# A change to a kernel

A Trainium2 kernel in raw Bass. Each change is traced through the code before it is run; then its result is given, and at the end why.

## The inputs

The reference program's inputs, by name, type and shape:

~~~text
x: float32 [4, 256, 256]
ctx_512: float32 [4, 256, 64]
L0_attn_Wq: float32 [256, 256]
L0_attn_Wk: float32 [256, 64]
L0_attn_Wv: float32 [256, 64]
L0_attn_Wo: float32 [256, 256]
L0_xattn_Wq: float32 [256, 256]
L0_xattn_Wkv_expand: float32 [512, 64]
L0_xattn_Wout: float32 [256, 256]
L0_ffn_gate_w: float32 [8, 256]
L0_ffn_w_gate: float32 [8, 256, 176]
L0_ffn_w_up: float32 [8, 256, 176]
L0_ffn_w_down: float32 [8, 176, 256]
L0_ffn_sw_gate: float32 [256, 176]
L0_ffn_sw_up: float32 [256, 176]
L0_ffn_sw_down: float32 [176, 256]
~~~

## The kernel

This version passes the check below. Parts that the changes do not touch are left out, as marked.

~~~python
from contextlib import ExitStack
import concourse.bass as bass
from concourse import mybir
ALU = mybir.AluOpType
ACT = mybir.ActivationFunctionType
F32 = mybir.dt.float32
BF16 = mybir.dt.bfloat16
I32 = mybir.dt.int32
U32 = mybir.dt.uint32
AX = mybir.AxisListType
P = 128
B, S, E = 4, 256, 256
T = B * S
NT = T // P
KC = E // P
H1, G1, D1 = 32, 8, 8
H2, D2, LAT = 16, 16, 64
HG = 4
NX, F = 8, 176
FT = (NX + 1) * F
FC = (FT + P - 1) // P
FCR = NX * F // P
FL = FT - (FC - 1) * P
DOWN_CUT = FC // 2
PARTS = 3
Q_PART = (0, 1, 2, 0, 1, 0)
K_PART = (0, 0, 0, 1, 1, 2)
STACK = len(Q_PART)
ROWS = STACK * 16
EPS = 1e-5
RSQRT_GUESS = 0x5F3759DF
NEWTON = 3
NBANK = 8
NPLACE = 3
N_WEIGHTS = 6
LAG_Q2 = 12
MISC = NBANK - 1
VBANK = 6
GROUPS = [(0, b, g) for b in range(B) for g in range(G1)] + [(1, b, g) for b in range(B) for g in range(H2 // HG)]
PER = (G1, H2 // HG)
DH = (D1, D2)
NK = (G1, H2)
NH = (H1, H2)
class Timeline:
    def __init__(self):
        self.pass1, self.pass2 = {}, {}
        self.items = {}
        self.chain = {}
        self.afterwards = {}
        for b in range(1, B):
            s = PER[0] * (b - 1) + 1
            for i, kind in enumerate(("q1", "k1", "v1")):
                self.add(s + i, 1, (kind, b))
            self.slow_split(s + 1, "q1", b)
            self.fast_split(s + 1, "k1", b)
            self.hook(s + 3, "stack_first", b)
        for b in range(B):
            s = PER[0] * b + 5
            self.add(s, 1, ("k2", b))
            self.slow_split(s + 1, "k2", b)
            self.add(s + 1, 1, ("v2", b))
        for i in range(N_WEIGHTS):
            self.hook(PER[0] + 3 + 2 * i, "weights", i)
        ready = {(0, b): 0 for b in range(B)}
        p1 = p2 = -1
        n = 0
        while n < len(GROUPS):
            a, b, _ = GROUPS[n]
            for i in range(PER[a]):
                p1 = max(p1 + 1, ready[a, b])
                self.pass1[p1] = n + i
            self.add(p1 + 1, 1, ("neg", a, b))
            self.hook(p1 + 1, "negmax", a, b)
            p2 = max(p2, p1 + 2)
            for i in range(PER[a]):
                p2 = p2 + 1
                self.pass2[p2] = n + i
                if i % HG == HG - 1:
                    self.hook(p2 + 1, "put", n + i - HG + 1)
            s = p2 + 1
            i = B * a + b + NPLACE
            if B <= i < 2 * B:
                self.hook(s, "stack_k2", i - B)
            self.hook(s + 1, "fetch", a, b)
            self.late(s + 3, "scale", a, b)
            self.add(s + 4, 1, ("out", a, b))
            self.late(s + 4, "stats", a + 1, b)
            self.hook(s + 5, "newton", a + 1, b)
            self.late(s + 6, "norm", a + 1, b)
            self.add(s + 7, 1, ("turn", a + 1, b))
            self.add(s + 8, 1, ("q2" if a == 0 else "router", b))
            if a == 0:
                self.fast_split(s + 8, "q2", b)
                ready[1, b] = s + LAG_Q2
            else:
                self.late(s + 8, "gates_a", b)
                self.late(s + 9, "gates_b", b)
                self.add(s + 10, 1, ("gates", b))
            n += PER[a]
        self.attn_steps = p2 + 2
        self.moe0 = self.attn_steps
        self.steps = self.moe0 + 2 * FC + 1
    def slow_split(self, s, *piece):
        self.hook(s, "rest", *piece)
        self.hook(s, "middle", *piece)
        self.hook(s + 1, "split", *piece)
        self.hook(s + 1, "store", *piece)
    def fast_split(self, s, *piece):
        self.late(s, "split", *piece)
        self.hook(s + 1, "store", *piece)
    def late(self, s, *what):
        self.afterwards.setdefault(s, []).append(what)
    def hook(self, s, *what):
        self.chain.setdefault(s, []).append(what)
    def add(self, s, slot, what):
        self.items.setdefault((s, slot), []).append(what)
def rsqrt_steps(eng, link, y, v, t, done=None):
    for k in range(NEWTON):
        link(eng.tensor_tensor(t, y, y, ALU.mult))
        link(eng.tensor_tensor(t, t, v, ALU.mult))
        link(eng.tensor_scalar(t, t, -0.5, 1.5, ALU.mult, ALU.add))
        last = eng.tensor_tensor(y, y, t, ALU.mult)
        if done is None or k < NEWTON - 1:
            link(last)
        else:
            last.then_inc(done, 1)
def decoder_kernel(nc, x, w_first, w_small, w_latent, w_up, w_down, w_down_last, out):
    line = Timeline()
    with ExitStack() as stack:
        def sb(name, shape, dt=F32):
            return stack.enter_context(nc.sbuf_tensor(name, shape, dt))
        def sem(name):
            return stack.enter_context(nc.semaphore(name))
        def sems(name, n):
            return [sem(f"{name}{i}") for i in range(n)]
        def scratch(name, shape, dt):
            return nc.dram_tensor(name, shape, dt, kind="Internal").ap()
        q_dram = [scratch(f"q_parts{a}", (PARTS, E, T), BF16) for a in range(2)]
        k_dram = [scratch(f"k_parts{a}", (STACK, NK[a] * DH[a], T), BF16) for a in range(2)]
        o_dram = [scratch(f"o_raw{a}", (B, DH[a] + 1, NH[a], S), F32) for a in range(2)]
        ps = stack.enter_context(nc.psum_tensor("ps", [P, NBANK, 512], F32))
        psb = ps[:, :, :].bitcast(BF16)
        res = sb("res", [P, NT, E])
        xnT = sb("xnT", [P, KC, T])
        stats = sb("stats", [P, 4, 2, 6])
        mean_var = sb("mean_var", [P, 4, 2, 2])
        var_eps = sb("var_eps", [P, 4, 2])
        rstd = sb("rstd", [P, 4, 2])
        newton = sb("newton", [P, 4, 2])
        w_small_s = sb("w_small_s", [P, KC, 3 * E + NX])
        wo_s = [w_small_s[:, :, 0:E], w_small_s[:, :, 2 * E:3 * E]]
        wq2 = w_small_s[:, :, E:2 * E]
        gate_T = w_small_s[:, :, 3 * E:3 * E + NX]
        up_s = sb("up_s", [P, 2, KC, FT])
        down = sb("down", [P, FC, E])
        NQKV = E + 2 * G1 * D1
        shared = sb("shared", [P, 5 * 512])
        wqkv = shared[:, 0:KC * NQKV].rearrange("p (c n) -> p c n", c=KC)
        latent = shared[0:LAT, KC * NQKV:KC * NQKV + T + 2 * E]
        wkv2 = latent[:, 0:2 * E]
        ctx_T = latent[:, 2 * E:2 * E + T]
        silu = shared[:, 0:2 * 512].rearrange("p (c n) -> p c n", c=2)
        hidden = shared[:, 2 * 512:4 * 512].rearrange("p (c n) -> p c n", c=2)
        mid = shared[:, 4 * 512:5 * 512]
        ident = sb("ident", [P, P])
        identb = sb("identb", [P, P], BF16)
        mask = sb("mask", [P, P], BF16)
        ones = sb("ones", [PARTS, S], BF16)
        select = sb("select", [PARTS * NX, NX * F], BF16)
        number = sb("number", [P, NX])
        q_stack = sb("q_stack", [ROWS + PARTS, H1, NPLACE, S], BF16)
        k_stack = sb("k_stack", [ROWS + PARTS, H2, NPLACE, S], BF16)
        NPB = 2
        exact = sb("exact", [P, NPB, KC, S])
        parts = sb("parts", [P, NPB, PARTS, KC, S], BF16)
        v_s = [sb("v0", [P, NT, G1 * (D1 + 1) + 32]), sb("v1", [P, NT, H2 * (D2 + 1) + 32])]
        v_head = [v_s[a][:, :, 0:(G1, H2)[a] * (DH[a] + 1)].rearrange("p t (h d) -> p t h d", d=DH[a] + 1)
                  for a in range(2)]
        rowmax = sb("rowmax", [P, 2, 2 * H1])
        neg_rest = sb("neg_rest", [P, 2, 2 * H1])
        neg_parts = sb("neg_parts", [P, 2, PARTS, 2 * H1], BF16)
        neg_T = sb("neg_T", [H1, 2, PARTS, S], BF16)
        probs = sb("probs", [P, 2, 3, 512])
        xn_first = probs[:, :, :, :].rearrange("p a b c -> p (a b c)")[:, 0:B * 2 * E]\
            .rearrange("p (b h e) -> p b h e", b=B, h=2)
        xn = sb("xn", [P, 2, E])
        NRAW = 2 * HG
        o_raw = sb("o_raw", [P, NRAW, S])
        o_T = sb("o_T", [P, KC, S])
        r_T = sb("r_T", [P, S])
        logits = sb("logits", [P, 2, NX])
        shifted = sb("shifted", [P, 2, NX])
        expd = sb("expd", [P, 2, NX])
        prob = sb("prob", [P, 2, NX])
        small = sb("small", [P, 4, 2])
        top = sb("top", [P, 2, 8])
        top_at = sb("top_at", [P, 2, 8], U32)
        top_w = sb("top_w", [P, 2, 2])
        top_f = sb("top_f", [P, 2, 2])
        gate0 = sb("gate0", [P, 2, NX])
        gate1 = sb("gate1", [P, 2, NX])
        gate_parts = sb("gate_parts", [P, 2, PARTS, NX], BF16)
        gates_T = sb("gates_T", [PARTS * NX, T], BF16)
        s_x = sems("x_loaded", B)
        s_wqkv = sem("wqkv_loaded")
        s_small = sem("small_weights_loaded")
        s_latent = sem("latent_loaded")
        s_moe = sem("expert_weights_loaded")
        s_ones = sem("ones_rows_stored")
        s_kzero = sem("k_rows_zeroed")
        s_qzero = sem("q_rows_zeroed")
        s_sel = sem("select_copied")
        s_ident = sem("identity_made")
        s_mask = sem("mask_made")
        s_onesrow = sem("ones_made")
        s_const = sem("constants_made")
        s_xn = sem("xn_done")
        s_mm = sem("item_in_psum")
        s_item = sem("item_copied_out")
        s_split = [sem("split_by_vector"), sem("split_by_pool")]
        s_rest = sem("rest_of_piece")
        s_middle = sem("middle_of_piece")
        s_stats = sem("variance_and_guess")
        s_rstd = sem("rstd_done")
        s_parts_out = sems("parts_stored", NPB)
        s_qst = [sems("q0_stacked", B), sems("q1_stacked", B)]
        s_kst = [sems("k0_stacked", B), sems("k1_stacked", B)]
        s_p1 = sem("scores_for_max")
        s_max = sem("maxima_done")
        s_neg = sem("negmax_parts")
        s_nst = [sems("neg0_stacked", B), sems("neg1_stacked", B)]
        s_p2 = sem("scores_for_exp")
        s_exp = sem("exp_done")
        s_keep = sem("masked")
        s_pv = sem("pv_done")
        s_raw = sem("o_raw_copied")
        s_put = sems("o_raw_stored", len(GROUPS) // HG)
        s_vones = sem("v_ones_set")
        s_oT = sem("o_T_loaded")
# ... lines 240 to 254 left out
        def linker(eng, s):
            count = [0]
            def link(ins, n=1):
                count[0] += n
                ins.then_inc(s, n)
                eng.wait_ge(s, count[0])
                return ins
            return link
        first = [("turn", 0, 0), ("q1", 0), ("k1", 0), ("v1", 0)] + [("turn", 0, b) for b in range(1, B)]
        later = []
        for s in range(line.steps):
            later += line.items.get((s, 0), []) + line.items.get((s, 1), [])
        number_of = {it: k for k, it in enumerate(first + later)}
        def by_pool(piece):
            return piece[0] == "k2" or (piece[0] == "q1" and piece[1] > 0)
        pieces = [it for it in first + later if it[0] in ("q1", "k1", "q2", "k2")]
        piece_of = {p: i for i, p in enumerate(pieces)}
        splitter = [1 if by_pool(p) else 0 for p in pieces]
        split_no = [splitter[:i + 1].count(splitter[i]) for i in range(len(pieces))]
        n_stores = {"q1": KC, "q2": KC, "k1": PARTS, "k2": PARTS * KC}
        def stores_until(i):
            return sum(n_stores[pieces[k][0]] for k in range(i % NPB, i + 1, NPB))
        def chains(kind):
            found = [w[1:] for s in range(line.steps) for w in line.chain.get(s, []) + line.afterwards.get(s, [])
                     if w[0] == kind]
            return {w: i for i, w in enumerate(found)}
        order = {k: chains(k) for k in ("negmax", "scale", "gates_a", "gates_b")}
        norm_of = {(0, b): b for b in range(B)} | {w: B + i for w, i in chains("norm").items()}
        NORM_ORDER = {k: ab for ab, k in norm_of.items()}
        last_group = {GROUPS[n][:2]: n for n in range(len(GROUPS))}
        def head_slots(n):
            a, _, g = GROUPS[n]
            return slice(g, H1, G1) if a == 0 else slice(HG * g, HG * g + HG)
        def place_of(a, b):
            return (B * a + b) % NPLACE
        block = stack.enter_context(nc.Block())
        @block.sync
        def _(sp):
            def load_x(b):
                sp.dma_start(res[:, 2 * b:2 * b + 2, :], x[b].rearrange("(h p) e -> p h e", p=P)).then_inc(s_x[b], 16)
            load_x(0)
            sp.dma_start(wqkv[:, :, :], w_first).then_inc(s_wqkv, 16)
            for b in range(1, B):
                load_x(b)
            sp.dma_start(latent[:, :], w_latent).then_inc(s_latent, 16)
            sp.dma_start(w_small_s[:, :, :], w_small).then_inc(s_small, 16)
            sp.wait_ge(s_onesrow, 1)
            for place in range(NPLACE):
                sp.dma_start(k_stack[ROWS:ROWS + PARTS, :, place, :],
                             ones[:, None, :].to_broadcast([PARTS, H2, S])).then_inc(s_ones, 16)
            def store_parts(piece):
                kind, b = piece
                i = piece_of[piece]
                a = 0 if kind in ("q1", "k1") else 1
                dram = (q_dram if kind[0] == "q" else k_dram)[a]
                rows = min(P, dram.shape[1])
                buf = i % NPB
                sp.wait_ge(s_split[splitter[i]], split_no[i])
                for c in range(dram.shape[1] // rows):
                    dst = dram[:, rows * c:rows * c + rows, b * S:b * S + S].rearrange("j r t -> r j t")
                    if kind[0] == "q":
                        sp.dma_start(dst, parts[:, buf, :, c, :]).then_inc(s_parts_out[buf], 16)
                        continue
                    for part in range(PARTS):
                        slots = [j for j in range(STACK) if K_PART[j] == part]
                        sp.dma_start(dst[:, slots[0]:slots[-1] + 1, :],
                                     parts[0:rows, buf, part, c, :][:, None, :].to_broadcast([rows, len(slots), S]))\
                          .then_inc(s_parts_out[buf], 16)
            def stored(piece):
                i = piece_of[piece]
                sp.wait_ge(s_parts_out[i % NPB], 16 * stores_until(i))
            def place_free(a, b):
                i = B * a + b - NPLACE
                if i >= 0:
                    sp.wait_ge(s_p2, 2 * last_group[i // B, i % B] + 2)
            def load_q(a, b):
                d = DH[a]
                tok = slice(b * S, b * S + S)
                r = 0
                for n in range(PARTS, 0, -1):
                    sp.dma_start(q_stack[r:r + n * d, 0:NH[a], place_of(a, b), :],
                                 q_dram[a][0:n, :, tok].rearrange("j (d h) t -> (j d) h t", d=d))\
                      .then_inc(s_qst[a][b], 16)
                    r += n * d
            def load_k(a, b):
                d = DH[a]
                sp.dma_start(k_stack[0:STACK * d, 0:NK[a], place_of(a, b), :],
                             k_dram[a][:, :, b * S:b * S + S].rearrange("j (d h) t -> (j d) h t", d=d))\
                  .then_inc(s_kst[a][b], 16)
            def stack_first(b):
                stored(("q1", b))
                place_free(0, b)
                sp.wait_ge(s_qzero, min(b + 1, NPLACE))
                load_q(0, b)
                stored(("k1", b))
                sp.wait_ge(s_kzero, 1)
                load_k(0, b)
            store_parts(("q1", 0))
            store_parts(("k1", 0))
            stack_first(0)
            for s in range(line.steps):
                for what, *arg in line.chain.get(s, []):
                    if what == "store":
                        store_parts(tuple(arg))
                        if arg[0] == "q2":
                            b = arg[1]
                            stored(("q2", b))
                            place_free(1, b)
                            load_q(1, b)
                    if what == "weights":
                        i, = arg
                        if i < 2 * KC:
                            w, c = divmod(i, KC)
                            sp.dma_start(up_s[:, w, c, :], w_up[:, w, c, :]).then_inc(s_moe, 16)
                        elif i < 2 * KC + 1:
                            sp.dma_start(down[:, 0:DOWN_CUT, :], w_down[:, 0:DOWN_CUT, :]).then_inc(s_moe, 16)
                            sp.wait_ge(s_const, 1)
                            for p in range(1, PARTS):
                                sp.dma_start(select[NX * p:NX * p + NX, :], select[0:NX, :]).then_inc(s_sel, 16)
                        else:
                            sp.dma_start(down[:, DOWN_CUT:FC - 1, :], w_down[:, DOWN_CUT:FC - 1, :])\
                              .then_inc(s_moe, 16)
# ... lines 377 to 394 left out
                    if what == "negmax":
                        a, b = arg
                        i = order["negmax"][a, b]
                        sp.wait_ge(s_item, number_of["neg", a, b] + 1)
                        for p in range(PARTS):
                            sp.dma_start(q_stack[ROWS + p:ROWS + p + 1, 0:NH[a], place_of(a, b), :],
                                         neg_T[0:NH[a], i % 2, p, :]).then_inc(s_nst[a][b], 16)
                    if what == "fetch":
                        a, b = arg
                        i = order["scale"][a, b]
                        d = DH[a]
                        for n0 in range(last_group[a, b] + 1 - PER[a], last_group[a, b], HG):
                            sp.wait_ge(s_put[n0 // HG], 16 * HG)
                        if i >= 1:
                            sp.wait_ge(s_scaled, i)
                            sp.wait_ge(s_mm, number_of["out", (i - 1) // B, (i - 1) % B] + 1)
                        sp.dma_start(r_T[:, :], o_dram[a][b, d:d + 1].to_broadcast([d // KC, NH[a], S]))\
                          .then_inc(s_rT, 16)
                        sp.dma_start(o_T[:, :, :], o_dram[a][b, 0:d].rearrange("(c d) h t -> (d h) c t", c=KC))\
                          .then_inc(s_oT, 16)
                if s in (line.moe0 + FC, line.moe0 + 2 * FC):
                    hf = 0 if s == line.moe0 + FC else 1
                    for k in range(2):
                        sp.wait_ge(s_y, 2 * hf + k + 1)
# ... lines 419 to 421 left out
        def piece_views(piece):
            i = piece_of[piece]
            rows, chunks = (G1 * D1, 1) if piece[0] == "k1" else (P, KC)
            return exact[0:rows, i % NPB, 0:chunks, :], *(parts[0:rows, i % NPB, j, 0:chunks, :]
                                                          for j in range(PARTS))
        def split(eng, link, piece):
            r, hi, mid_, lo = piece_views(piece)
            eng.wait_ge(s_item, number_of[piece] + 1)
            link(eng.tensor_tensor(r, r, hi, ALU.subtract))
            link(eng.tensor_copy(mid_, r))
            eng.tensor_tensor(lo, r, mid_, ALU.subtract).then_inc(s_split[0], 1)
        @block.gpsimd
        def _(pool):
            link = linker(pool, seq_p)
            link(pool.memset(ident[:, :], 0.0))
            pool.affine_select(out=ident[:, :], in_=ident[:, :], compare_op=ALU.not_equal, fill=1.0, base=0,
                               pattern=[[-1, P]], channel_multiplier=1).then_inc(s_ident, 1)
            pool.memset(ones[:, :], 1.0).then_inc(s_onesrow, 1)
            pool.memset(v_s[0][:, :, :], 1.0).then_inc(s_vones, 1)
            pool.memset(k_stack[0:ROWS, 0:G1, :, :].bitcast(U32), 0).then_inc(s_kzero, 1)
            pool.memset(q_stack[0:ROWS, :, 0, :].bitcast(U32), 0).then_inc(s_qzero, 1)
            pool.wait_ge(s_ident, 1)
            pool.tensor_copy(identb[:, :], ident[:, :])
            link(pool.memset(mask[:, :], 0.0))
            pool.affine_select(out=mask[:, :], in_=mask[:, :], compare_op=ALU.is_ge, fill=-1e30, base=0,
                               pattern=[[-1, P]], channel_multiplier=1).then_inc(s_mask, 1)
            for place in range(1, NPLACE):
                pool.memset(q_stack[0:ROWS, :, place, :].bitcast(U32), 0).then_inc(s_qzero, 1)
            pool.memset(v_s[1][:, :, :], 1.0).then_inc(s_vones, 1)
            for e in range(NX):
                pool.memset(number[:, e:e + 1], float(e))
            link(pool.memset(select[0:NX, :], 1.0))
            link(pool.affine_select(out=select[0:NX, :], in_=select[0:NX, :], compare_op=ALU.is_ge, fill=0.0,
                                    base=0, pattern=[[1, NX * F]], channel_multiplier=-F))
            pool.affine_select(out=select[0:NX, :], in_=select[0:NX, :], compare_op=ALU.is_ge, fill=0.0,
                               base=F - 1, pattern=[[-1, NX * F]], channel_multiplier=F).then_inc(s_const, 1)
            for s in range(line.steps):
                if s in line.pass2:
                    n = line.pass2[s]
                    for u, count in ((0, 2 * n + 1), (2, 2 * n + 2)):
                        blk = probs[:, n % 2, u, :].rearrange("p (h q) -> p h q", h=HG)
                        pool.wait_ge(s_exp, count)
                        pool.affine_select(out=blk, in_=blk, compare_op=ALU.is_ge, fill=0.0, base=0,
                                           pattern=[[0, HG], [1, P]], channel_multiplier=-1).then_inc(s_keep, 1)
                for what, *arg in line.chain.get(s, []):
                    piece = tuple(arg)
                    if what == "rest":
                        r, hi, _, _ = piece_views(piece)
                        pool.wait_ge(s_item, number_of[piece] + 1)
                        pool.tensor_tensor(r, r, hi, ALU.subtract).then_inc(s_rest, 1)
                    if what == "split" and by_pool(piece):
                        r, _, mid_, lo = piece_views(piece)
                        pool.wait_ge(s_middle, split_no[piece_of[piece]])
                        pool.tensor_tensor(lo, r, mid_, ALU.subtract).then_inc(s_split[1], 1)
                    if what == "newton":
                        k = norm_of[piece]
                        pool.wait_ge(s_stats, k - B + 1)
                        v, y, t = (z[:, k % 4, :] for z in (var_eps, rstd, newton))
                        rsqrt_steps(pool, link, y, v, t, s_rstd)
        @block.scalar
        def _(act):
            def copy(dst, src, scale=None):
                return act.activation(dst, src, ACT.Copy, scale=scale) if scale else act.copy(dst, src)
            def copy_item(it):
                if it[0] == "out":
                    return
                k = number_of[it]
                bank = k % NBANK if k < len(first) else MISC
                act.wait_ge(s_mm, k + 1)
                kind = it[0]
                if kind == "turn":
                    b = it[2]
                    last = copy(xnT[:, :, b * S:b * S + S], ps[:, bank, :].rearrange("p (c t) -> p c t", c=KC))
                elif kind in ("q1", "q2", "k1", "k2"):
                    i = piece_of[it]
                    buf = i % NPB
                    rows, chunks = (G1 * D1, 1) if kind == "k1" else (P, KC)
                    scale = {"q1": D1 ** -0.5, "q2": D2 ** -0.5}.get(kind)
                    if i >= NPB:
                        j = i - NPB
                        act.wait_ge(s_split[splitter[j]], split_no[j])
                        act.wait_ge(s_parts_out[buf], 16 * stores_until(j))
                    src = ps[0:rows, bank, 0:chunks * S].rearrange("p (c t) -> p c t", c=chunks)
                    copy(exact[0:rows, buf, 0:chunks, :], src, scale)
                    last = copy(parts[0:rows, buf, 0, 0:chunks, :], src, scale)
                elif kind == "v1":
                    b = it[1]
                    act.wait_ge(s_vones, 1)
                    last = copy(v_head[0][:, 2 * b:2 * b + 2, :, 0:D1],
                                ps[:, bank, 0:2 * G1 * D1].rearrange("p (t g d) -> p t g d", t=2, d=D1))
                elif kind == "v2":
                    b = it[1]
# ... lines 514 to 516 left out
                elif kind == "neg":
                    a, b = it[1:]
                    i = order["negmax"][a, b]
                    if i >= 2:
                        a0, b0 = (i - 2) // B, (i - 2) % B
                        act.wait_ge(s_nst[a0][b0], 16 * PARTS)
                    last = copy(neg_T[0:NH[a], i % 2, :, :],
                                psb[0:NH[a], bank, 0:PARTS * S].rearrange("p (j t) -> p j t", j=PARTS))
# ... lines 525 to 532 left out
            for s in range(line.steps):
# ... lines 534 to 553 left out
                if 0 <= c < 2 * FC:
                    rows = FL if c % FC == FC - 1 else P
                    act.wait_ge(s_g, c + 1)
                    if c >= 2:
                        act.wait_ge(s_h, c - 1)
                    act.activation(silu[0:rows, c % 2, :], ps[0:rows, c % 2, :], ACT.Silu).then_inc(s_silu, 1)
                for what, *arg in line.chain.get(s, []):
                    if what == "middle":
# ... lines 562 to 565 left out
                for what, *arg in line.afterwards.get(s, []):
                    if what == "gates_a":
                        act.wait_ge(s_ga, order["gates_a"][tuple(arg)] + 1)
                        act.activation(expd[:, :, :], shifted[:, :, :], ACT.Exp).then_inc(s_gexp, 1)
        @block.vector
        def _(dve):
            link = linker(dve, seq_v)
            def variance(k, b):
                for h in range(2):
                    last = dve.bn_stats(stats[:, k % 4, h, :], res[:, 2 * b + h, :])
                link(last)
                for h in range(2):
                    last = dve.bn_aggr(mean_var[:, k % 4, h, :], stats[:, k % 4, h, :])
                link(last)
                link(dve.tensor_scalar(var_eps[:, k % 4, :], mean_var[:, k % 4, :, 1], EPS, None, ALU.add))
            def guess(v, y):
                link(dve.tensor_scalar(y.bitcast(I32), v.bitcast(I32), 1, None, ALU.arith_shift_right))
                return dve.tensor_scalar(y.bitcast(I32), y.bitcast(I32), -1, RSQRT_GUESS, ALU.mult, ALU.add)
            def rsqrt(k0, k1):
                v, y, t = (z[:, k0:k1, :] for z in (var_eps, rstd, newton))
                link(guess(v, y))
                rsqrt_steps(dve, link, y, v, t)
            def normed(k, b, dst):
                for h in range(2):
                    last = dve.tensor_scalar(dst[:, h, :], res[:, 2 * b + h, :], mean_var[:, k % 4, h, 0:1],
                                             rstd[:, k % 4, h:h + 1], ALU.subtract, ALU.mult)
                last.then_inc(s_xn, 1)
            def gates(b):
                i = order["gates_b"][b,]
                total, inv, den, rden = (small[:, k, :] for k in range(4))
# ... lines 596 to 632 left out
            for s in range(line.steps):
# ... lines 634 to 659 left out
                for what, *arg in line.afterwards.get(s, []):
# ... lines 661 to 681 left out
                    if what == "norm":
# ... lines 683 to 685 left out
                        if k > B:
                            dve.wait_ge(s_mm, number_of[("turn",) + NORM_ORDER[k - 1]] + 1)
                        normed(k, b, xn)
                    if what == "gates_a":
                        b, = arg
                        dve.wait_ge(s_item, number_of["router", b] + 1)
                        link(dve.tensor_reduce(small[:, 0, :], logits[:, :, :], AX.X, ALU.max))
                        dve.tensor_tensor(shifted[:, :, :], logits[:, :, :],
# ... lines 694 to 698 left out
                if 0 <= c < 2 * FC:
# ... lines 700 to 711 left out
                    else:
                        dve.tensor_tensor(hidden[0:rows, c % 2, :], silu[0:rows, c % 2, :],
                                          ps[0:rows, 2 + c % 2, :], ALU.mult).then_inc(s_h, 1)
                if c in (FC, 2 * FC):
                    hf = c // FC - 1
                    dve.wait_ge(s_down, FC * (hf + 1))
                    for k in range(2):
                        tiles = res[:, 4 * hf + 2 * k:4 * hf + 2 * k + 2, :]
                        dve.tensor_tensor(tiles, ps[:, 5 + k, :].rearrange("p (t e) -> p t e", t=2), tiles,
                                          ALU.add).then_inc(s_y, 1)
        @block.tensor
        def _(pe):
            def mm(dst, lhsT, rhs, start=True, stop=True):
                return pe.matmul(dst, lhsT, rhs, start=start, stop=stop)
            def item(it):
# ... lines 727 to 734 left out
                if kind == "turn":
# ... lines 736 to 738 left out
                    for h in range(2):
                        for c in range(KC):
                            last = pe.transpose(dst[:, S * c + P * h:S * c + P * h + P], src[:, h, P * c:P * c + P],
                                                ident[:, :])
                elif kind in ("q1", "q2", "k1"):
                    b = it[1]
                    pe.wait_ge(s_item, number_of["turn", 1 if kind == "q2" else 0, b] + 1)
                    w, m, c0 = {"q1": (wqkv, P, 0), "k1": (wqkv, G1 * D1, E), "q2": (wq2, P, 0)}[kind]
                    for n in range(1 if kind == "k1" else KC):
                        for c in range(KC):
                            last = mm(dst[0:m, S * n:S * n + S], w[:, c, c0 + m * n:c0 + m * n + m],
                                      xnT[:, c, b * S:b * S + S], c == 0, c == KC - 1)
                elif kind == "v1":
                    b = it[1]
                    w = G1 * D1
                    for h in range(2):
                        t = 2 * b + h
# ... lines 756 to 767 left out
                elif kind == "neg":
# ... lines 769 to 771 left out
                    pe.wait_ge(s_neg, i + 1)
                    for j in range(PARTS):
                        for qb in range(2):
                            last = pe.transpose(psb[0:w, bank, S * j + P * qb:S * j + P * qb + P],
                                                neg_parts[:, i % 2, j, w * qb:w * qb + w], identb[:, :])
                elif kind == "out":
                    _, a, b = it
                    pe.wait_ge(s_scaled, order["scale"][a, b] + 1)
                    for h in range(2):
                        for c in range(KC):
                            last = mm(dst[:, E * h:E * h + E], o_T[:, c, P * h:P * h + P], wo_s[a][:, c, :],
                                      c == 0, c == KC - 1)
                elif kind == "router":
                    b = it[1]
                    pe.wait_ge(s_item, number_of["turn", 2, b] + 1)
                    for h in range(2):
                        t = 2 * b + h
                        for c in range(KC):
                            last = mm(dst[:, NX * h:NX * h + NX], xnT[:, c, P * t:P * t + P], gate_T[:, c, :],
                                      c == 0, c == KC - 1)
                else:
                    b = it[1]
                    pe.wait_ge(s_gp, order["gates_b"][b,] + 1)
                    for h in range(2):
                        last = pe.transpose(psb[0:PARTS * NX, bank, P * h:P * h + P],
                                            gate_parts[:, h, :, :].rearrange("p j e -> p (j e)"), identb[:, :])
                last.then_inc(s_mm, 1)
            def scores_max(n, blocks):
                a, b, g = GROUPS[n]
                rows = ROWS
                place = place_of(a, b)
                heads = range(H1)[head_slots(n)]
                for bank, qb, kb in blocks:
                    if qb == kb:
                        mm(ps[:, bank, :], identb[:, :], mask[:, None, :].to_broadcast([P, HG, P]), True, False)
                    for j, h in enumerate(heads):
                        last = mm(ps[:, bank, P * j:P * j + P],
                                  q_stack[0:rows, h, place, P * qb:P * qb + P],
                                  k_stack[0:rows, g if a == 0 else h, place, P * kb:P * kb + P],
                                  qb != kb, qb != kb or j == HG - 1)
                last.then_inc(s_p1, 1)
            def scores_exp(n, blocks):
                a, b, g = GROUPS[n]
                rows = ROWS + PARTS
                place = place_of(a, b)
                for bank, qb, kb in blocks:
                    q = q_stack[0:rows, head_slots(n), place, P * qb:P * qb + P]
                    if a == 0:
                        last = mm(ps[:, bank, :], k_stack[0:rows, g, place, P * kb:P * kb + P], q)
                        continue
                    for j, h in enumerate(range(H1)[head_slots(n)]):
                        last = mm(ps[:, bank, P * j:P * j + P], k_stack[0:rows, h, place, P * kb:P * kb + P],
                                  q_stack[0:rows, h, place, P * qb:P * qb + P])
                last.then_inc(s_p2, 1)
            def weigh(n):
                a, b, g = GROUPS[n]
                d = DH[a] + 1
                pe.wait_ge(s_keep, 2 * n + 2)
                if n >= 1:
                    pe.wait_ge(s_raw, n)
                heads = [g if a == 0 else h for h in range(H1)[head_slots(n)]]
                for kb in range(2):
                    for j, h in enumerate(heads):
                        last = mm(ps[32 * j:32 * j + 32, VBANK, P * kb:S],
                                  v_s[a][:, 2 * b + kb, d * h:d * h + 32],
                                  probs[:, n % 2, 2 * kb:2, P * j:P * j + P] if kb == 0 else
                                  probs[:, n % 2, 2, P * j:P * j + P], kb == 0, kb == 1)
                last.then_inc(s_pv, 1)
            pe.wait_ge(s_ident, 1)
            pe.wait_ge(s_wqkv, 16)
            for it in first:
                item(it)
            pe.wait_ge(s_item, len(first))
            pe.wait_ge(s_mask, 1)
            pe.wait_ge(s_ones, 16 * NPLACE)
            pe.wait_ge(s_latent, 16)
            pe.wait_ge(s_small, 16)
            for s in range(line.steps):
                for it in line.items.get((s, 0), []):
                    item(it)
                m, n, before = line.pass1.get(s), line.pass2.get(s), line.pass2.get(s - 1)
                if m is not None:
                    a, b, g = GROUPS[m]
                    if g == 0:
                        pe.wait_ge(s_qst[a][b], 16 * PARTS)
                        pe.wait_ge(s_kst[a][b], 16)
                    if m >= 1:
                        pe.wait_ge(s_max, 2 * m - 1)
                    scores_max(m, [(0, 0, 0)])
                if n is not None:
                    a, b, g = GROUPS[n]
                    if g == 0:
                        pe.wait_ge(s_nst[a][b], 16 * PARTS)
                    if n >= 1:
                        pe.wait_ge(s_exp, 2 * n - 1)
                    scores_exp(n, [(3, 0, 0)])
                for it in line.items.get((s, 1), []):
                    item(it)
                if m is not None:
                    if m >= 1:
                        pe.wait_ge(s_max, 2 * m)
                    scores_max(m, [(1, 1, 0), (2, 1, 1)])
                if n is not None:
                    if n >= 1:
                        pe.wait_ge(s_exp, 2 * n)
                    scores_exp(n, [(4, 1, 0), (5, 1, 1)])
                if before is not None:
                    weigh(before)
                c = s - line.moe0
                if c == 0:
                    pe.wait_ge(s_raw, len(GROUPS))
                    pe.wait_ge(s_moe, 16 * (N_WEIGHTS + 1))
                    pe.wait_ge(s_sel, 16 * (PARTS - 1))
                if 0 <= c < 2 * FC:
                    hf, fc = divmod(c, FC)
                    m = FL if fc == FC - 1 else P
                    if fc == 0:
                        pe.wait_ge(s_item, number_of["gates", 2 * hf + 1] + 1)
                    tok = slice(512 * hf, 512 * hf + 512)
                    if c >= 2:
# ... lines 892 to 901 left out
                if 1 <= c <= 2 * FC:
                    hf, fc = divmod(c - 1, FC)
                    r = FL if fc == FC - 1 else P
                    pe.wait_ge(s_h, c)
                    if fc == 0 and hf == 1:
                        pe.wait_ge(s_y, 2)
                    for t in range(4):
                        last = pe.matmul(ps[:, 5 + t // 2, E * (t % 2):E * (t % 2) + E],
                                         hidden[0:r, (c - 1) % 2, P * t:P * t + P], down[0:r, fc, :],
                                         start=fc == 0 and t % 2 == 0, stop=fc == FC - 1,
                                         skip_group_check=True)
                    last.then_inc(s_down, 1)
def by_dim(w, heads):
    return w.reshape(w.shape[0], heads, -1).transpose(0, 2, 1).reshape(w.shape[0], -1)
def rows_on_partitions(w):
    return w.reshape(-1, P, w.shape[1]).transpose(1, 0, 2)
def kernel(x, ctx_512, L0_attn_Wq, L0_attn_Wk, L0_attn_Wv, L0_attn_Wo, L0_xattn_Wq, L0_xattn_Wkv_expand,
# ... lines 919 to 923 left out
    (x, ctx, wq, wk, wv, wo, xwq, xwkv, xwo, gate_w, w_gate, w_up, w_down, sw_gate, sw_up, sw_down) = (
        np.asarray(a) for a in (
            x, ctx_512, L0_attn_Wq, L0_attn_Wk, L0_attn_Wv, L0_attn_Wo, L0_xattn_Wq, L0_xattn_Wkv_expand,
            L0_xattn_Wout, L0_ffn_gate_w, L0_ffn_w_gate, L0_ffn_w_up, L0_ffn_w_down, L0_ffn_sw_gate, L0_ffn_sw_up,
            L0_ffn_sw_down))
    first = np.concatenate([by_dim(wq, H1), by_dim(wk, G1), wv], 1)
    strips = xwo.reshape(E, H2 // HG, HG, D2).transpose(0, 2, 1, 3).reshape(E, E)
    small = np.concatenate([by_dim(wo.T, H1).T, by_dim(xwq.T, H2), by_dim(strips, H2).T, gate_w.T], 1)
# ... lines 932 to 947 left out
    for name, a in arrays.items():
        given[f"in_{name}"] = a = np.ascontiguousarray(a)
        args.append(nc.dram_tensor(f"in_{name}", a.shape, mybir.dt.from_np(a.dtype), kind="ExternalInput").ap())
    args.append(nc.dram_tensor("out", (B, S, E), F32, kind="ExternalOutput").ap())
# ... lines 952 to 955 left out
~~~

## The check

Each version is built for the chip and then run in the instruction-level simulator with its race detector on. The run must end, and the outputs must be finite and agree with the reference within bounds. A version can fail by a data race, a semaphore race, a deadlock, NaN or inf, wrong values, a read of memory that it has not written, or a refusal by the build. The simulator fills memory that was never written with NaN and refuses most reads of bytes that still belong to an earlier tile.

## Change 1, to the kernel above

~~~diff
--- before.py
+++ after.py
@@ -26,7 +26,7 @@
 Q_PART = (0, 1, 2, 0, 1, 0)
 K_PART = (0, 0, 0, 1, 1, 2)
 STACK = len(Q_PART)
-ROWS = STACK * 16
+ROWS = P - PARTS
 EPS = 1e-5
 RSQRT_GUESS = 0x5F3759DF
 NEWTON = 3
@@ -60,7 +60,7 @@
             self.slow_split(s + 1, "k2", b)
             self.add(s + 1, 1, ("v2", b))
         for i in range(N_WEIGHTS):
-            self.hook(PER[0] + 3 + 2 * i, "weights", i)
+            self.hook(PER[0] + 7 + 3 * i, "weights", i)
         ready = {(0, b): 0 for b in range(B)}
         p1 = p2 = -1
         n = 0
@@ -82,20 +82,20 @@
             if B <= i < 2 * B:
                 self.hook(s, "stack_k2", i - B)
             self.hook(s + 1, "fetch", a, b)
-            self.late(s + 3, "scale", a, b)
-            self.add(s + 4, 1, ("out", a, b))
-            self.late(s + 4, "stats", a + 1, b)
-            self.hook(s + 5, "newton", a + 1, b)
-            self.late(s + 6, "norm", a + 1, b)
-            self.add(s + 7, 1, ("turn", a + 1, b))
-            self.add(s + 8, 1, ("q2" if a == 0 else "router", b))
+            self.late(s + 4, "scale", a, b)
+            self.add(s + 5, 1, ("out", a, b))
+            self.late(s + 5, "stats", a + 1, b)
+            self.hook(s + 6, "newton", a + 1, b)
+            self.late(s + 7, "norm", a + 1, b)
+            self.add(s + 8, 0, ("turn", a + 1, b))
+            self.add(s + 9, 0, ("q2" if a == 0 else "router", b))
             if a == 0:
-                self.fast_split(s + 8, "q2", b)
+                self.fast_split(s + 9, "q2", b)
                 ready[1, b] = s + LAG_Q2
             else:
-                self.late(s + 8, "gates_a", b)
-                self.late(s + 9, "gates_b", b)
-                self.add(s + 10, 1, ("gates", b))
+                self.late(s + 9, "gates_a", b)
+                self.late(s + 10, "gates_b", b)
+                self.add(s + 11, 0, ("gates", b))
             n += PER[a]
         self.attn_steps = p2 + 2
         self.moe0 = self.attn_steps
@@ -168,8 +168,8 @@
         ones = sb("ones", [PARTS, S], BF16)
         select = sb("select", [PARTS * NX, NX * F], BF16)
         number = sb("number", [P, NX])
-        q_stack = sb("q_stack", [ROWS + PARTS, H1, NPLACE, S], BF16)
-        k_stack = sb("k_stack", [ROWS + PARTS, H2, NPLACE, S], BF16)
+        q_stack = sb("q_stack", [P, H1, NPLACE, S], BF16)
+        k_stack = sb("k_stack", [P, H2, NPLACE, S], BF16)
         NPB = 2
         exact = sb("exact", [P, NPB, KC, S])
         parts = sb("parts", [P, NPB, PARTS, KC, S], BF16)
@@ -206,7 +206,7 @@
         s_small = sem("small_weights_loaded")
         s_latent = sem("latent_loaded")
         s_moe = sem("expert_weights_loaded")
-        s_ones = sem("ones_rows_stored")
+        s_ones = sems("ones_rows_stored", H2 // G1)
         s_kzero = sem("k_rows_zeroed")
         s_qzero = sem("q_rows_zeroed")
         s_sel = sem("select_copied")
@@ -298,10 +298,12 @@
                 load_x(b)
             sp.dma_start(latent[:, :], w_latent).then_inc(s_latent, 16)
             sp.dma_start(w_small_s[:, :, :], w_small).then_inc(s_small, 16)
-            sp.wait_ge(s_onesrow, 1)
-            for place in range(NPLACE):
-                sp.dma_start(k_stack[ROWS:ROWS + PARTS, :, place, :],
-                             ones[:, None, :].to_broadcast([PARTS, H2, S])).then_inc(s_ones, 16)
+            def store_ones(k):
+                sp.wait_ge(s_onesrow, 1)
+                sp.wait_ge(s_kzero, k + 1)
+                sp.dma_start(k_stack[ROWS:P, G1 * k:G1 * k + G1, :, :].rearrange("p h c t -> p (h c) t"),
+                             ones[:, None, :].to_broadcast([PARTS, G1 * NPLACE, S])).then_inc(s_ones[k], 16)
+            store_ones(0)
             def store_parts(piece):
                 kind, b = piece
                 i = piece_of[piece]
@@ -352,6 +354,7 @@
             store_parts(("q1", 0))
             store_parts(("k1", 0))
             stack_first(0)
+            store_ones(1)
             for s in range(line.steps):
                 for what, *arg in line.chain.get(s, []):
                     if what == "store":
@@ -438,15 +441,17 @@
                                pattern=[[-1, P]], channel_multiplier=1).then_inc(s_ident, 1)
             pool.memset(ones[:, :], 1.0).then_inc(s_onesrow, 1)
             pool.memset(v_s[0][:, :, :], 1.0).then_inc(s_vones, 1)
-            pool.memset(k_stack[0:ROWS, 0:G1, :, :].bitcast(U32), 0).then_inc(s_kzero, 1)
-            pool.memset(q_stack[0:ROWS, :, 0, :].bitcast(U32), 0).then_inc(s_qzero, 1)
+            pool.memset(k_stack[:, 0:G1, :, :].bitcast(U32), 0).then_inc(s_kzero, 1)
+            pool.memset(q_stack[:, :, 0, :].bitcast(U32), 0).then_inc(s_qzero, 1)
             pool.wait_ge(s_ident, 1)
             pool.tensor_copy(identb[:, :], ident[:, :])
             link(pool.memset(mask[:, :], 0.0))
             pool.affine_select(out=mask[:, :], in_=mask[:, :], compare_op=ALU.is_ge, fill=-1e30, base=0,
                                pattern=[[-1, P]], channel_multiplier=1).then_inc(s_mask, 1)
             for place in range(1, NPLACE):
-                pool.memset(q_stack[0:ROWS, :, place, :].bitcast(U32), 0).then_inc(s_qzero, 1)
+                pool.memset(q_stack[:, :, place, :].bitcast(U32), 0).then_inc(s_qzero, 1)
+                if place == 1:
+                    pool.memset(k_stack[:, G1:H2, :, :].bitcast(U32), 0).then_inc(s_kzero, 1)
             pool.memset(v_s[1][:, :, :], 1.0).then_inc(s_vones, 1)
             for e in range(NX):
                 pool.memset(number[:, e:e + 1], float(e))
@@ -812,7 +817,7 @@
                 last.then_inc(s_p1, 1)
             def scores_exp(n, blocks):
                 a, b, g = GROUPS[n]
-                rows = ROWS + PARTS
+                rows = P
                 place = place_of(a, b)
                 for bank, qb, kb in blocks:
                     q = q_stack[0:rows, head_slots(n), place, P * qb:P * qb + P]
@@ -843,7 +848,7 @@
                 item(it)
             pe.wait_ge(s_item, len(first))
             pe.wait_ge(s_mask, 1)
-            pe.wait_ge(s_ones, 16 * NPLACE)
+            pe.wait_ge(s_ones[0], 16)
             pe.wait_ge(s_latent, 16)
             pe.wait_ge(s_small, 16)
             for s in range(line.steps):
@@ -855,6 +860,8 @@
                     if g == 0:
                         pe.wait_ge(s_qst[a][b], 16 * PARTS)
                         pe.wait_ge(s_kst[a][b], 16)
+                        if a == 1 and b == 0:
+                            pe.wait_ge(s_ones[1], 16)
                     if m >= 1:
                         pe.wait_ge(s_max, 2 * m - 1)
                     scores_max(m, [(0, 0, 0)])
~~~

### Trace

1. Hunks in order.
   - `ROWS` goes from 96 to 125, so the last three partitions are 125..127.
   - The weights hooks move to steps 15, 18, 21, 24, 27, 30 (they were 11..21).
   - scale, out, stats, newton and norm each move one step later. turn, q2/router and gates also move one step later, and from slot 1 to slot 0.
   - `q_stack` and `k_stack` are 128 partitions tall.
   - `s_ones` becomes two semaphores.
   - `store_ones(k)` replaces the three ones DMAs, with a second call after `stack_first(0)`.
   - The memsets cover all partitions, and a new one covers k heads 8..15.
   - `scores_exp` reads 128 rows. PE waits `s_ones[0]` before its loop and `s_ones[1]` at (1,0).

2. Space and shape. Free bytes per partition of both stacks are unchanged, and only the partition count grows, so SBUF does not grow. One semaphore is added. `s_put` holds 12, the q, k and neg stacks 8 each, and `s_x` 4; the printed names stay far from 256. The ones DMA has destination `[3, 24, 256]`: h steps 3*256 and c steps 256, so `(h c)` merges to one stride. The source broadcasts to `[3, 24, 256]`. Partitions come from dim 0, as the Trainium skill's SBUF page requires. The memsets and matmuls start at partition 0 with 128 or 125 rows, and the DMAs starting at 125 involve no compute engine.

3. Are rows 96..124 defined wherever `scores_max` reads them (`rows = ROWS`, now 125)? For q, `pool.memset(q_stack[:, :, 0, :]...)` and the two loop memsets cover all three places. SP waits `s_qzero` at 1, 2, 3 in `stack_first` before `load_q`, and PE waits `s_qst`, so they are ordered. For k heads 0..7 the first memset covers them, and SP waits `s_kzero` 1. For k heads 8..15, `load_k(1, b)` writes only rows 0..95, so the new memset supplies zeros in 96..124. PE reads them first at (1,0), behind `pe.wait_ge(s_ones[1], 16)`, whose DMA was issued after `s_kzero >= 2`. Zeros times zeros add nothing.

4. Can the late memset of heads 8..15 overwrite loaded k2 data? `load_k(1, 0)` belongs to hook `stack_k2` at step 26 (body left out, but in the SP block). SP executes `store_ones(1)`, with its wait on `s_kzero` 2, before the step loop, so every later SP DMA is issued after the memset. During a=0, PE reads only heads g in 0..7, disjoint from that memset.

5. Rows 125..127. The memset of k heads 0..7 now covers the ones rows, and `store_ones(0)` waits `s_kzero` 1. The memset of q place 1 covers the negmax rows. negmax (0,1) is issued at step 16, and `stack_first(1)` at step 4 already waited `s_qzero` 2. Place 2: step 12 waits 3, negmax comes at 24. Place 0: `stack_first(0)` waits 1. Ordered in each case.

6. Could SP hang in `store_ones(1)`? Pool reaches its second `s_kzero` increment after waiting only on `s_ident` and its own `link` counts. No SP event is needed, so no cycle forms. Increments 1 and 2 both come from Pool. Each `s_ones[k]` has one DMA, so 16 means fully landed.

7. Schedule by hand. pass2 for a=0 runs 10-17, 18-25, 26-33, 34-41, giving s = 18, 26, 34, 42. For a=1, pass1 runs 32-35, 38-41, 46-49, 54-57; pass2 runs 42-45, 46-49, 52-55, 60-63; s = 46, 50, 56, 64. moe0 = 65 and FC = 13. The new events:
   - scale late: 22, 30, 38, 46, 50, 54, 60, 68.
   - out (slot 1), stats late: 23, 31, 39, 47, 51, 55, 61, 69.
   - norm late: 25, 33, 41, 49, 53, 57, 63, 71.
   - turn (slot 0): 26, 34, 42, 50, 54, 58, 64, 72.
   - q2: 27, 35, 43, 51; router: 55, 59, 65, 73; gates: 57, 61, 67, 75.

8. Does any item follow an out in the same slot, so that PE would need DVE's late stats before its own later scores? The other slot 1 items are at 1-3, 9-11, 17-19 (q1, k1, v1), 5, 13, 21, 29 (k2), 6, 14, 22, 30 (v2) and 8, 16, 24, 32, 36, 42, 50, 58 (neg). None coincides with an out. Steps 42, 50, 51, 55, 58, 61 hold a slot 0 and a slot 1 item, the slot 0 one first; at 51, 55, 61 the out comes last. PE runs slot 0 then slot 1, and `later` numbers them the same way. ACT's placement of slot 0 copies is left out and cannot be judged.

9. Does `fetch` still close? Fetches stay at 19, 27, 35, 43, 47, 51, 57, 65. The one at 47 waits `s_scaled` 4 (late 46) and out (0,3), now in PE step 47 itself. PE at 47 reaches it after first-block scores of groups with g != 0, which need no new SP DMA. At 51 the wait is on out (1,0) in step 51, behind q2(3). ACT's copy of q2(3) needs q2_1 stored, issued at 36. No cycle. The one at 57 needs out at 55, and 65 needs out at 61.

10. Is q2 in time? The q2 stores are at 28, 36, 44, 52, with pass1 of a=1 at 32, 38, 46, 54. `place_free` needs pass2 of (0,1), (0,2), (0,3), (1,0), ending 25, 33, 41, 45, all earlier. Piece order is kept: k2_2 at 21, q2_0 at 27, k2_3 at 29, q2_1 at 35, so the two-buffer rotation does not change.

11. Single buffers. `xn`: norm k=8 at 53 waits the turn of step 50; k=9 at 57 that of 54; k=11 at 71 that of 64. `logits`: gates_b(0) at 56 precedes DVE's norm at 57, which leads to turn 58, router 59 and its copy; 60 before 63 and 66 before 71 likewise. At late step 51 DVE takes split then stats; at 55 gates_a then stats, matching PE item order.

12. MoE. At step 65 PE needs gates 1 (issued 61); at 78 it needs gates 3 (issued 75). The items still pending at 65..75 use bank 7, while the printed MoE code uses banks 0-3 and 5-6. Silu at c=8 (step 73) needs only `s_h` of c=6, so `gates_a` is reached. Weight loads end with hook 30 and land in `up_s` and `down`, which have no earlier user. PE waits for all at 65, and the select copy at 27 waits `s_const`, set in Pool's setup.

13. Weighing. The riskiest new access is `scores_max` reading k rows 96..124 of heads 8..15, closed by `pe.wait_ge(s_ones[1], 16)` behind `sp.wait_ge(s_kzero, k + 1)`. The remaining risk is the unseen ACT handling of slot 0. No fault is found in the printed lines, so a pass is forecast.

Verdict before the run: it passes the check (chance of passing: 87 in 100).

### Result

The version passed the check.

## Why change 1 passed

A near version failed with a semaphore race:

~~~text
SemaphoreRace: SP (I-79) increments semaphore 108:ones_rows_stored from 16 to 32 and is not ordered after PE (I-2461)'s wait for it >= 16, which can be met by SP (I-61) (incremented it to 16) and also by this update: on hardware the wait may pass after either.
~~~

From that version to this one:

~~~diff
--- before.py
+++ after.py
@@ -207,5 +207,5 @@
         s_latent = sem("latent_loaded")
         s_moe = sem("expert_weights_loaded")
-        s_ones = sem("ones_rows_stored")
+        s_ones = sems("ones_rows_stored", H2 // G1)
         s_kzero = sem("k_rows_zeroed")
         s_qzero = sem("q_rows_zeroed")
@@ -303,5 +303,5 @@
                 sp.wait_ge(s_kzero, k + 1)
                 sp.dma_start(k_stack[ROWS:P, G1 * k:G1 * k + G1, :, :].rearrange("p h c t -> p (h c) t"),
-                             ones[:, None, :].to_broadcast([PARTS, G1 * NPLACE, S])).then_inc(s_ones, 16)
+                             ones[:, None, :].to_broadcast([PARTS, G1 * NPLACE, S])).then_inc(s_ones[k], 16)
             store_ones(0)
             def store_parts(piece):
@@ -849,5 +849,5 @@
             pe.wait_ge(s_item, len(first))
             pe.wait_ge(s_mask, 1)
-            pe.wait_ge(s_ones, 16)
+            pe.wait_ge(s_ones[0], 16)
             pe.wait_ge(s_latent, 16)
             pe.wait_ge(s_small, 16)
@@ -862,5 +862,5 @@
                         pe.wait_ge(s_kst[a][b], 16)
                         if a == 1 and b == 0:
-                            pe.wait_ge(s_ones, 32)
+                            pe.wait_ge(s_ones[1], 16)
                     if m >= 1:
                         pe.wait_ge(s_max, 2 * m - 1)
~~~

The easiest place to break was the completion count of the ones rows. The old kernel had three DMAs on one `s_ones`, but PE waited once, for the total `16 * NPLACE`. Now PE needs the first DMA alone before its step loop, and the second only at (1,0).

The near version kept one semaphore with waits for 16 and 32. Its message names SP I-79, which raises `ones_rows_stored` from 16 to 32, as not ordered after PE I-2461's wait for 16. That wait was meant for I-61. SP issues `store_ones(1)` after `sp.wait_ge(s_kzero, k + 1)`, and nothing makes its increment follow PE's wait or I-61's increment. `then_inc(s_ones[k], 16)`, with waits on `s_ones[0]` and `s_ones[1]`, leaves each wait a single incrementer.

The message gives the rule. The Trainium skill's DMA page agrees: two DMAs in flight on one semaphore can fill a count before the first has landed. By that page a DMA over 3 partitions uses k = 3, and 13 arrives at once, so two such DMAs could show 26 with no data landed (not run).

The rest holds too: `store_ones` waits for the full-height memsets of k, and `stack_first` waits for `s_qzero` before `load_q`, so no memset lands late on the ones rows or on loaded rows.

On a chip. No chip run of this version is shown, and a pass in the simulator leaves that open.

The trace in hindsight. The forecast was right. Step 6 decided it: "Each `s_ones[k]` has one DMA, so 16 means fully landed." Steps 3 to 5 close the padding rows 96..124 and the ones and negmax rows 125..127. Recomputing the timeline gives the same hooks, pass1 and pass2 ranges, moe0 = 65 and FC = 13. One clause is too strong: step 12 says that Silu at c=8 "needs only `s_h` of c=6", but the printed lines also have `act.wait_ge(s_g, c + 1)` before it. That wait did not stop the run. Step 4 relied on the left-out body of `stack_k2`, though its argument needs only SP program order. Step 8 left ACT's placement of slot 0 copies open, and step 12 relied partly on left-out MoE lines; the passing run settles those doubts for the simulator only.

To carry over. When one wait for the total of several DMAs is split into an early and a late wait, check that each later DMA's increment of the early wait's semaphore is ordered after that wait or after the increments that it counts; a semaphore per awaited DMA ensures this.
